# A change to a kernel

A Trainium2 kernel in Tile for eight cores. Each change is traced through the code before it is run; then its result is given, and at the end why.

## The inputs

From the reference program:

~~~python
kernel_name = 'mk_macaron_d1_jaxref_r4_75b678'
_drawn_inputs = setup_float32
def setup_float32(seed: int=0):
    np.random.seed(seed)
    _w = jnp.asarray
    def _L0_attn_setup():
        import jax, jax.numpy as jnp
        import numpy as np
        D_MODEL = 256
        D_K = 256
        B = 4
        T = 512
        key = jax.random.key(0)
        k_x, k_q, k_k, k_v = jax.random.split(key, 4)
        s = 1.0 / np.sqrt(D_MODEL)
        return {'x': jax.random.normal(k_x, (B, T, D_MODEL), dtype=jnp.float32), 'Wq': jax.random.normal(k_q, (D_MODEL, D_K), dtype=jnp.float32) * s, 'Wk': jax.random.normal(k_k, (D_MODEL, D_K), dtype=jnp.float32) * s, 'Wv': jax.random.normal(k_v, (D_MODEL, D_K), dtype=jnp.float32) * s}
    _L0_attn_in = _L0_attn_setup()
    def _L0_ffn_setup():
        import jax, jax.numpy as jnp
        import numpy as np
        BLOCK = 16
        _GRID = jnp.array([0.0, 0.5, 1.0, 1.5, 2.0, 3.0, 4.0, 6.0], dtype=jnp.float32)
        _MID = jnp.array([0.25, 0.75, 1.25, 1.75, 2.5, 3.5, 5.0], dtype=jnp.float32)
        def fp4_quant_dequant(x):
            shape = x.shape
            xb = x.reshape(shape[:-1] + (shape[-1] // BLOCK, BLOCK))
            scale = jnp.max(jnp.abs(xb), axis=-1, keepdims=True) / 6.0
            scale = jnp.maximum(scale, jnp.float32(1e-12))
            xn = xb / scale
            idx = jnp.searchsorted(_MID, jnp.abs(xn))
            q = _GRID[idx] * jnp.sign(xn) * scale
            return q.reshape(shape)
        def fp4_linear(x, w):
            xq = fp4_quant_dequant(x)
            wq = fp4_quant_dequant(w)
            return jnp.einsum('bsk,nk->bsn', xq, wq)
        key = jax.random.key(0)
        k1, k2, k3, k4 = jax.random.split(key, 4)
        H, I = (256, 704)
        x = jax.random.normal(k1, (4, 1024, H), dtype=jnp.float32)
        w_gate = jax.random.normal(k2, (I, H), dtype=jnp.float32) * 0.02
        w_up = jax.random.normal(k3, (I, H), dtype=jnp.float32) * 0.02
        w_down = jax.random.normal(k4, (H, I), dtype=jnp.float32) * 0.02
        return {'x': x, 'w_gate': w_gate, 'w_up': w_up, 'w_down': w_down}
    _L0_ffn_in = _L0_ffn_setup()
    _d = {'L0_attn_x': _L0_attn_in['x'], 'L0_attn_Wq': _L0_attn_in['Wq'], 'L0_attn_Wk': _L0_attn_in['Wk'], 'L0_attn_Wv': _L0_attn_in['Wv'], 'L0_ffn_w_gate': _L0_ffn_in['w_gate'], 'L0_ffn_w_up': _L0_ffn_in['w_up'], 'L0_ffn_w_down': _L0_ffn_in['w_down']}
    _x0 = _d['L0_attn_x']
    _d['L0_attn_x'] = jax.random.normal(jax.random.fold_in(jax.random.key(0), 1), (4, 2048, 256), dtype=_x0.dtype)
    del _x0
    return _d
def setup_float32(seed=0):
    import zlib
    import numpy as np
    out = dict(_drawn_inputs(seed))
    spreads = {}
    factors = {}
    for name, (base, spread) in spreads.items():
        noise = np.random.default_rng([zlib.crc32(name.encode()), seed]).standard_normal(out[name].shape)
        drawn = base * np.exp(spread * noise) if base else spread * noise
        out[name] = jnp.asarray(drawn.astype(out[name].dtype))
    for name, factor in factors.items():
        out[name] = (out[name] * factor).astype(out[name].dtype)
    return out
def setup_inputs():
    return {k: jnp.asarray(v).astype(jnp.bfloat16) for k, v in setup_float32(0).items()}
~~~

## The kernel

This version passes the check below.

~~~python
import numpy as np
import concourse.bass as bass
from concourse import mybir
from concourse.masks import make_identity
F32 = mybir.dt.float32
BF = mybir.dt.bfloat16
F16 = mybir.dt.float16
I16 = mybir.dt.int16
ALU = mybir.AluOpType
ACTF = mybir.ActivationFunctionType
AX = mybir.AxisListType
NT = 8
NU = 4
D = 256
I = 704
NB_X = 16
NB_H = 44
SHIFT = 16384.0
C6 = SHIFT / 6.0
FLOOR = 1e-12 * SHIFT
EPS = 1e-5
GROUPS = [list(range(8))]
def input_shard_spec():
    return {
        "L0_attn_x": (("core_a", "core_b"), None, None),
        "L0_ffn_w_gate": (("core_a", "core_b", "hbm"), None),
        "L0_ffn_w_up": (("core_a", "core_b", "hbm"), None),
        "L0_ffn_w_down": (("core_a", "core_b", "hbm"), None),
    }
def kernel(tc, ins, outs):
    nc = tc.nc
    x = ins["L0_attn_x"]
    out = outs[0]
    with (
        tc.sbuf_pool(name="const", bufs=1) as cp,
        tc.sbuf_pool(name="keep", bufs=1) as kp,
        tc.sbuf_pool(name="work", bufs=3) as wp,
        tc.psum_pool(name="pg", bufs=2) as pg,
        tc.psum_pool(name="pu", bufs=2) as pu,
        tc.psum_pool(name="ptp", bufs=2) as ptp,
        tc.psum_pool(name="pacc", bufs=2) as pacc,
        nc.allow_low_precision(reason="bf16 operands"),
    ):
        pid = nc.partition_id()
        par = pid % 2
        pair = pid // 2
        xin = kp.tile([128, NT, D], BF, name="xin")
        wgu_my = cp.tile([128, 2, 2, 88], BF, name="wgu_my")
        wgu = cp.tile([128, 4, 8, 88], BF, name="wgu")
        wd_my = cp.tile([128, 6, 32], BF, name="wd_my")
        wd = cp.tile([128, 6, 8, 32], BF, name="wd")
        kall = [kp.tile([128, 8, 2, 2, 128], BF, name=f"kall{t}") for t in range(NU)]
        oall = [kp.tile([128, 8, D], BF, name=f"oall{t}") for t in range(NT)]
        kmine = [kp.tile([128, 2, 2, 128], BF, name=f"kmine{t}") for t in range(NU)]
        kpair = [kp.tile([128, 2, 2, 2, 128], BF, name=f"kpair{t}") for t in range(NU)]
        omine = [kp.tile([128, D], BF, name=f"omine{t}") for t in range(NT)]
        x1 = [kp.tile([128, D], F32, name=f"x1_{t}") for t in range(NT)]
        x2 = [kp.tile([128, D], F32, name=f"x2_{t}") for t in range(NT)]
        qT = [kp.tile([128, 2, 128], BF, name=f"qT{t}") for t in range(NT)]
        vv = [kp.tile([128, 2, D + 1], BF, name=f"vv{t}") for t in range(NT)]
        wgu_raw = cp.tile([88, 2, D], BF, name="wgu_raw")
        for g, nm in enumerate(("L0_ffn_w_gate", "L0_ffn_w_up")):
            (nc.scalar, nc.sync)[g].dma_start(out=wgu_raw[:, g, :], in_=ins[nm][:, :])
        xr = x[0, :, :].rearrange("(i h p) d -> h p i d", h=2, p=128)
        for c in range(2):
            nc.sync.dma_start(
                out=xin[:, 4 * c:4 * c + 4, :],
                in_=xr[bass.ds(par, 1), :, 4 * c:4 * c + 4, :].rearrange("o p i d -> (o p) i d"),
            )
        wd_raw = cp.tile([32, I], BF, name="wd_raw")
        nc.scalar.dma_start(out=wd_raw[:], in_=ins["L0_ffn_w_down"][:, :])
        wqkv = cp.tile([128, 3, 2, D], BF, name="wqkv")
        for w_, nm in enumerate(("L0_attn_Wq", "L0_attn_Wk", "L0_attn_Wv")):
            nc.sync.dma_start(out=wqkv[:, w_], in_=ins[nm][:, :].rearrange("(c p) k -> p c k", p=128))
        tri = np.triu(np.ones((128, 128), np.float32))
        m0 = np.concatenate([tri, np.zeros((128, 128), np.float32)], 1)
        m1 = np.concatenate([np.ones((128, 128), np.float32), tri], 1)
        mtab = nc.inline_tensor(np.stack([m0, m1]).astype(np.float32), name="masktab")
        mask = cp.tile([128, 2, 128], BF, name="mask")
        nc.gpsimd.dma_start(
            out=mask[:].rearrange("p a b -> p (a b)"),
            in_=mtab[bass.ds(par, 1), :, :].rearrange("o p f -> (o p) f"),
        )
        ident = cp.tile([128, 128], BF, name="ident")
        make_identity(nc, ident[:])
        pwe = cp.tile([128, 2], F32, name="pwe")
        nc.gpsimd.memset(pwe[:], -0.5)
        for t in range(NT):
            nc.gpsimd.memset(vv[t][:, :, D:D + 1], 1.0)
        nc.gpsimd.memset(wd_my[0:64, 5, :], 0.0)
        def rnd(v, n, eng_add):
            w = wp.tile(list(v.shape), F16, name=f"rnd_a{n}", bufs=1)
            q = wp.tile(list(v.shape), F16, name=f"rnd_q{n}", bufs=1)
            if eng_add is nc.gpsimd:
                nc.gpsimd.tensor_scalar(out=w[:].bitcast(I16), in0=v[:].bitcast(I16), scalar1=1.0,
                                        scalar2=255.0, op0=ALU.mult, op1=ALU.add)
            else:
                nc.vector.tensor_scalar(out=w[:].bitcast(I16), in0=v[:].bitcast(I16), scalar1=255.0,
                                        scalar2=None, op0=ALU.add)
            nc.vector.tensor_scalar(out=q[:].bitcast(I16), in0=w[:].bitcast(I16), scalar1=-512,
                                    scalar2=None, op0=ALU.bitwise_and)
            return q
        def quant_weight(raw, dq, np_, ng, nb, half):
            n = ng * nb
            am = wp.tile([np_, n], F32, name="w_am")
            s = wp.tile([np_, n], F32, name="w_s")
            r = wp.tile([np_, n], F32, name="w_r")
            v = wp.tile([np_, ng * nb * 16], F16, name=f"w_v{nb}", bufs=1)
            nc.vector.tensor_reduce(out=am[:], in_=raw.rearrange("p g (b j) -> p (g b) j", j=16),
                                    op=ALU.max, axis=AX.X, apply_absolute_value=True)
            nc.vector.tensor_scalar(out=s[:], in0=am[:], scalar1=C6, scalar2=FLOOR, op0=ALU.mult, op1=ALU.max)
            nc.vector.reciprocal(out=r[:], in_=s[:])
            for g in range(ng):
                sl = slice(g * nb, (g + 1) * nb)
                ev = slice(g * nb * 16, (g + 1) * nb * 16)
                nc.vector.tensor_tensor(
                    out=v[:, ev].rearrange("p (j b) -> p j b", j=16),
                    in0=raw[:, g, :].rearrange("p (b j) -> p j b", j=16),
                    in1=r[:, sl].unsqueeze(1).broadcast_to([np_, 16, nb]), op=ALU.mult)
            q = rnd(v, f"w{nb}", nc.vector)
            if half:
                nc.vector.tensor_scalar(out=s[:], in0=s[:], scalar1=0.5, scalar2=None, op0=ALU.mult)
            for g in range(ng):
                sl = slice(g * nb, (g + 1) * nb)
                ev = slice(g * nb * 16, (g + 1) * nb * 16)
                nc.vector.tensor_tensor(
                    out=dq[:, g, :].rearrange("p (j b) -> p j b", j=16),
                    in0=q[:, ev].rearrange("p (j b) -> p j b", j=16),
                    in1=s[:, sl].unsqueeze(1).broadcast_to([np_, 16, nb]), op=ALU.mult)
        with tc.collective(
            replica_groups=GROUPS,
            shared_outs=[wgu[:], wd[:], *[k[:] for k in kall], *[o[:] for o in oall]],
            sems=2 + NU + NT,
        ) as cc:
            sem = cc.sems
            wgu_dq = cp.tile([88, 2, D], BF, name="wgu_dq")
            quant_weight(wgu_raw[:], wgu_dq[:], 88, 2, NB_X, False)
            tp = ptp.tile([128, 4, 88], BF, name="tp")
            for g in range(2):
                for c in range(2):
                    nc.tensor.transpose(tp[:, 2 * g + c, :], wgu_dq[:, g, c * 128:(c + 1) * 128], ident[:88, :88])
            nc.scalar.copy(out=wgu_my[:].rearrange("p g c n -> p (g c) n"), in_=tp[:])
            inc = cc.remote_dma_broadcast_einops(
                wgu[:], wgu_my[:].rearrange("p g c n -> p (g c) n"), remote_sem=sem[0], repeat="R p k n -> S p k R n")
            cc.wait_inc(sem[0], inc, acquire=[wgu[:]])
            wd_dq = cp.tile([32, 1, I], BF, name="wd_dq")
            quant_weight(wd_raw[:].unsqueeze(1), wd_dq[:], 32, 1, NB_H, True)
            tp = ptp.tile([128, 6, 32], BF, name="tp")
            for c in range(6):
                lo = c * 128 if c < 5 else I - 128
                nc.tensor.transpose(tp[:, c, :], wd_dq[:, 0, lo:lo + 128], ident[:32, :32])
            nc.scalar.copy(out=wd_my[:, :5, :], in_=tp[:, :5, :])
            nc.scalar.copy(out=wd_my[64:128, 5, :], in_=tp[64:128, 5, :])
            inc = cc.remote_dma_broadcast_einops(
                wd[:], wd_my[:], remote_sem=sem[1], repeat="R p k n -> S p k R n")
            cc.wait_inc(sem[1], inc, acquire=[wd[:]])
            wT = cp.tile([128, 2, 2, D], BF, name="wT")
            for w_ in range(2):
                tp = ptp.tile([128, 2, D], BF, name="tp")
                for c in range(2):
                    for k in range(2):
                        nc.tensor.transpose(tp[:, k, c * 128:(c + 1) * 128],
                                            wqkv[:, w_, c, k * 128:(k + 1) * 128], ident[:])
                nc.scalar.copy(out=wT[:, w_], in_=tp[:])
            amat = cp.tile([128, 2, D], BF, name="amat")
            acc = pacc.tile([128, 2, D], F32, name="acc")
            for c in range(2):
                for k in range(2):
                    nc.tensor.matmul(acc[:, c, :], lhsT=wT[:, 0, k, c * 128:(c + 1) * 128], rhs=wT[:, 1, k, :],
                                     start=(k == 0), stop=(k == 1))
            nc.scalar.copy(out=amat[:], in_=acc[:])
            def stats(n, srcs, tag):
                st = wp.tile([128, n, 6], F32, name=f"st{tag}")
                mv = wp.tile([128, n, 2], F32, name=f"mv{tag}")
                ve = wp.tile([128, n], F32, name=f"ve{tag}")
                rs = wp.tile([128, n], F32, name=f"rs{tag}")
                nm = wp.tile([128, n], F32, name=f"nm{tag}")
                for i in range(n):
                    nc.vector.bn_stats(out=st[:, i, :], in_=srcs[i])
                for i in range(n):
                    nc.vector.bn_aggr(out=mv[:, i, :], in_=st[:, i, :])
                nc.gpsimd.tensor_scalar(out=ve[:], in0=mv[:, :, 1], scalar1=EPS, scalar2=None, op0=ALU.add)
                nc.gpsimd.tensor_tensor(out=rs[:], in0=ve[:], in1=pwe[:, :n], op=ALU.pow)
                nc.vector.scalar_tensor_tensor(out=nm[:], in0=mv[:, :, 0], scalar=-1.0, in1=rs[:],
                                               op0=ALU.mult, op1=ALU.mult)
                return rs, nm
            def fp4(src, n, nb, tag):
                w = nb * 16
                am = wp.tile([128, n, nb], F32, name=f"{tag}_am")
                s = wp.tile([128, n, nb], BF, name=f"{tag}_s")
                r = wp.tile([128, n, nb], BF, name=f"{tag}_r")
                v = wp.tile([128, n, w], F16, name=f"{tag}_v", bufs=2)
                a = wp.tile([128, n, w], F16, name=f"{tag}_a", bufs=2)
                q = wp.tile([128, n, w], F16, name=f"{tag}_q", bufs=2)
                dq = wp.tile([128, n, w], BF, name=f"{tag}_dq", bufs=2)
                v4 = lambda t: t[:].rearrange("p n (j b) -> p n j b", j=16)
                nc.vector.tensor_reduce(out=am[:], in_=src[:].rearrange("p n (j b) -> p n b j", j=16),
                                        op=ALU.max, axis=AX.X, apply_absolute_value=True)
                nc.vector.tensor_scalar(out=s[:], in0=am[:], scalar1=C6, scalar2=FLOOR, op0=ALU.mult, op1=ALU.max)
                nc.vector.reciprocal(out=r[:], in_=s[:])
                nc.vector.tensor_tensor(out=v4(v), in0=v4(src),
                                        in1=r[:].unsqueeze(2).broadcast_to([128, n, 16, nb]), op=ALU.mult)
                for i in range(n):
                    nc.gpsimd.tensor_scalar(out=a[:, i].bitcast(I16), in0=v[:, i].bitcast(I16), scalar1=1.0,
                                            scalar2=255.0, op0=ALU.mult, op1=ALU.add)
                    nc.vector.tensor_scalar(out=q[:, i].bitcast(I16), in0=a[:, i].bitcast(I16), scalar1=-512,
                                            scalar2=None, op0=ALU.bitwise_and)
                    nc.gpsimd.tensor_tensor(
                        out=dq[:, i].rearrange("p (j b) -> p j b", j=16),
                        in0=q[:, i].rearrange("p (j b) -> p j b", j=16),
                        in1=s[:, i].unsqueeze(1).broadcast_to([128, 16, nb]), op=ALU.mult)
                return dq
            class Unit:
                def __init__(self, first, ts):
                    self.first, self.ts, self.n = first, ts, len(ts)
                def src(self, i):
                    return xin[:, self.ts[i], :] if self.first else x2[self.ts[i]][:]
                def a(self):
                    n = self.n
                    rs, nm = stats(n, [self.src(i) for i in range(n)], "f")
                    xc = wp.tile([128, n, D], BF, name="xc")
                    for i in range(n):
                        nc.scalar.activation(xc[:, i].rearrange("p (j b) -> p b j", j=16),
                                             self.src(i).rearrange("p (b j) -> p b j", j=16), ACTF.Identity,
                                             bias=nm[:, i:i + 1], scale=rs[:, i:i + 1])
                    self.xq = fp4(xc, n, NB_X, "x")
                def b(self):
                    self.xT = []
                    for i in range(self.n):
                        tp = ptp.tile([128, 2, 128], BF, name="tp")
                        for c in range(2):
                            nc.tensor.transpose(tp[:, c, :], self.xq[:, i, c * 128:(c + 1) * 128], ident[:])
                        xT = wp.tile([128, 2, 128], BF, name="xT", bufs=6)
                        nc.scalar.copy(out=xT[:], in_=tp[:])
                        self.xT.append(xT)
                def c(self):
                    self.silus = []
                    self.hb = wp.tile([128, self.n, I], BF, name="hb", bufs=2)
                    for i in range(self.n):
                        for hf in range(2):
                            g = pg.tile([128, 512], F32, name="g")
                            u = pu.tile([128, 512], F32, name="u")
                            for w_, dst in ((0, g), (1, u)):
                                for c in range(2):
                                    nc.tensor.matmul(
                                        dst[:, :352], lhsT=self.xT[i][:, c, :],
                                        rhs=wgu[:, 2 * w_ + c].rearrange("p r n -> p (r n)")
                                        .rearrange("p (b j) -> p j b", j=16)[:, 8 * hf:8 * hf + 8, :],
                                        start=(c == 0), stop=(c == 1))
                            sg = wp.tile([128, 352], BF, name="sg")
                            self.silus.append(nc.scalar.activation(sg[:], g[:, :352], ACTF.Silu))
                            nc.vector.tensor_tensor(out=self.hb[:, i, 352 * hf:352 * hf + 352], in0=u[:, :352],
                                                    in1=sg[:], op=ALU.mult)
                def d(self):
                    self.hq = fp4(self.hb, self.n, NB_H, "h")
                def e(self):
                    for i, t in enumerate(self.ts):
                        tp = ptp.tile([128, 6, 128], BF, name="tp")
                        for c in range(6):
                            lo = c * 128 if c < 5 else I - 128
                            nc.tensor.transpose(tp[:, c, :], self.hq[:, i, lo:lo + 128], ident[:])
                        hT = wp.tile([128, 6, 128], BF, name="hT")
                        nc.scalar.copy(out=hT[:], in_=tp[:])
                        acc = pacc.tile([128, 2 * D], F32, name="acc")
                        for c in range(6):
                            nc.tensor.matmul(acc[:, :D], lhsT=hT[:, c, :], rhs=wd[:, c, :, :],
                                             start=(c == 0), stop=(c == 5 and not self.first))
                        if self.first:
                            nc.tensor.matmul(acc[:, :D], lhsT=ident[:], rhs=xin[:, t, :], start=False, stop=True)
                            nc.scalar.copy(out=x1[t][:], in_=acc[:, :D])
                        else:
                            nc.vector.tensor_tensor(out=omine[t][:], in0=acc[:, :D], in1=x2[t][:], op=ALU.add)
                            store(t)
            def prep_attn(u):
                ts = (2 * u, 2 * u + 1)
                rs, nm = stats(2, [x1[t][:] for t in ts], "p")
                xn = wp.tile([128, 2, D], BF, name="xn")
                for i, t in enumerate(ts):
                    nc.scalar.activation(xn[:, i], x1[t][:], ACTF.Identity, bias=nm[:, i:i + 1], scale=rs[:, i:i + 1])
                    tp = ptp.tile([128, 2, 128], BF, name="tp")
                    for c in range(2):
                        nc.tensor.transpose(tp[:, c, :], xn[:, i, c * 128:(c + 1) * 128], ident[:])
                    nc.scalar.copy(out=kmine[u][:, i], in_=tp[:])
                inc = cc.remote_dma_broadcast_einops(
                    kall[u][:].rearrange("p r i c n -> p r (i c n)"), kmine[u][:].rearrange("p i c n -> p (i c n)"),
                    remote_sem=sem[2 + u], repeat="R p n -> S p R n")
                cc.wait_inc(sem[2 + u], inc, acquire=[kall[u][:]])
                nc.sync.dma_start(
                    out=kpair[u][:].rearrange("p h i c n -> p h (i c n)"),
                    in_=kall[u][:].rearrange("p (b h) i c n -> p b h (i c n)", h=2)[:, bass.ds(pair, 1), :, :]
                    .rearrange("p o h m -> p (o h) m"))
                for i, t in enumerate(ts):
                    acc = pacc.tile([128, 2, 128], F32, name="acc")
                    for e in range(2):
                        for c in range(2):
                            nc.tensor.matmul(acc[:, e, :], lhsT=amat[:, c, e * 128:(e + 1) * 128],
                                             rhs=kmine[u][:, i, c, :], start=(c == 0), stop=(c == 1))
                    nc.scalar.copy(out=qT[t][:], in_=acc[:])
            def values(u):
                for i in range(2):
                    t = 2 * u + i
                    acc = pacc.tile([128, 2, D], F32, name="acc")
                    for hh in range(2):
                        for c in range(2):
                            nc.tensor.matmul(acc[:, hh, :], lhsT=kpair[u][:, hh, i, c, :], rhs=wqkv[:, 2, c, :],
                                             start=(c == 0), stop=(c == 1))
                    nc.scalar.copy(out=vv[t][:, :, :D], in_=acc[:])
            def attend(t):
                exps = []
                nkb = 2 * t + 2
                o = pacc.tile([128, 2 * D], F32, name="acc")
                for g0 in range(0, nkb, 4):
                    n = min(4, nkb - g0)
                    pool, nm = ((pg, "g"), (pu, "u"))[(g0 // 4) % 2]
                    s = pool.tile([128, 4, 128], F32, name=nm)
                    for j in range(n):
                        kb = g0 + j
                        for c in range(2):
                            nc.tensor.matmul(s[:, j, :], lhsT=kpair[kb // 4][:, kb % 2, (kb // 2) % 2, c, :],
                                             rhs=qT[t][:, c, :], start=(c == 0), stop=(c == 1))
                    pT = wp.tile([128, 4, 128], BF, name="pT")
                    exps.append(nc.scalar.activation(pT[:, :n, :], s[:, :n, :], ACTF.Exp, scale=1.0 / 16.0))
                    if g0 + n == nkb:
                        nc.gpsimd.tensor_tensor(out=pT[:, n - 2:n, :], in0=pT[:, n - 2:n, :], in1=mask[:], op=ALU.mult)
                    for j in range(n):
                        kb = g0 + j
                        nc.tensor.matmul(o[:, :D + 1], lhsT=pT[:, j, :], rhs=vv[kb // 2][:, kb % 2, :],
                                         start=(kb == 0), stop=(kb == nkb - 1))
                rl = wp.tile([128, 1], F32, name="rl")
                nc.vector.reciprocal(out=rl[:], in_=o[:, D:D + 1])
                nc.vector.scalar_tensor_tensor(out=x2[t][:], in0=o[:, :D], scalar=rl[:], in1=x1[t][:],
                                               op0=ALU.mult, op1=ALU.add)
                return exps
            def store(t):
                inc = cc.remote_dma_broadcast_einops(
                    oall[t][:], omine[t][:], remote_sem=sem[2 + NU + t], repeat="R p n -> S p R n")
                cc.wait_inc(sem[2 + NU + t], inc, acquire=[oall[t][:]])
                ov = out[:, :, :].rearrange("b (t h p) d -> t p b h d", h=2, p=128)
                for h in range(2):
                    nc.sync.dma_start(out=ov[t][:, :, h, :],
                                      in_=oall[t][:].rearrange("p (b h) d -> p b h d", h=2)[:, :, h, :])
            def after(later, earlier):
                for l in later:
                    for e in earlier:
                        tc.add_manual_dep(
                            l.ins if hasattr(l, "ins") and not isinstance(l, mybir.Instruction) else l,
                            (e.ins if hasattr(e, "ins") and not isinstance(e, mybir.Instruction) else e).name,
                            mybir.DependencyInfo(mybir.DependencyClass.NoSync, mybir.DependencyReason.DATA),
                            reason="activation table grouping")
            units = [Unit(True, (2 * u, 2 * u + 1)) for u in range(NU)] + \
                    [Unit(False, (2 * u, 2 * u + 1)) for u in range(NU)]
            attn_at = {3: (0, 1, 2, 3), 5: (4, 5), 6: (6, 7)}
            units[0].a()
            units[0].b()
            for s_ in range(2 * NU + 1):
                exps = []
                if s_ > 0:
                    units[s_ - 1].e()
                    if s_ - 1 < NU:
                        prep_attn(s_ - 1)
                for t in attn_at.get(s_, ()):
                    exps += attend(t)
                after(exps, units[s_ - 1].silus if s_ else [])
                if s_ < 2 * NU:
                    units[s_].c()
                    after(units[s_].silus, exps)
                    units[s_].d()
                if s_ + 1 < 2 * NU:
                    units[s_ + 1].a()
                    units[s_ + 1].b()
                if 0 < s_ <= NU:
                    values(s_ - 1)
~~~

## The check

Each version is built for the chip and then run in the instruction-level simulator with its race detector on. The run must end, and the outputs must be finite and agree with the reference within bounds. A version can fail by a data race, a semaphore race, a deadlock, NaN or inf, wrong values, a read of memory that it has not written, or a refusal by the build. The simulator fills memory that was never written with NaN and refuses most reads of bytes that still belong to an earlier tile. Tile gives a tile its slot at its first write; tiles of one tag take their slots in the order in which the code first writes them, while other ready work may be reordered; a deadlock over slots is found when the kernel is built.

## Change 1, to the kernel above

~~~diff
--- before.py
+++ after.py
@@ -35,15 +35,26 @@
         tc.sbuf_pool(name="const", bufs=1) as cp,
         tc.sbuf_pool(name="keep", bufs=1) as kp,
         tc.sbuf_pool(name="work", bufs=3) as wp,
-        tc.psum_pool(name="pg", bufs=2) as pg,
-        tc.psum_pool(name="pu", bufs=2) as pu,
-        tc.psum_pool(name="ptp", bufs=2) as ptp,
-        tc.psum_pool(name="pacc", bufs=2) as pacc,
+        tc.psum_pool(name="ps", bufs=1) as ps,
         nc.allow_low_precision(reason="bf16 operands"),
     ):
         pid = nc.partition_id()
         par = pid % 2
         pair = pid // 2
+        bank = [ps.tile([128, 512], F32, name=f"bank{i}") for i in range(8)]
+        def ring(views):
+            state = [0]
+            def take():
+                v = views[state[0] % len(views)]
+                state[0] += 1
+                return v
+            return take
+        take_g = ring([bank[i][:, :] for i in (0, 1)])
+        take_u = ring([bank[i][:, :] for i in (2, 3)])
+        take_tph = ring([bank[i][:, :384].bitcast(BF) for i in (4, 5)])
+        take_tpx = ring([bank[i][:, 384:].bitcast(BF) for i in (4, 5)])
+        take_acc = ring([bank[i][:, 256 * h:256 * h + 256] for h in (0, 1) for i in (6, 7)])
+        take_o = ring([bank[i][:, :D + 1] for i in (6, 7)])
         xin = kp.tile([128, NT, D], BF, name="xin")
         wgu_my = cp.tile([128, 2, 2, 88], BF, name="wgu_my")
         wgu = cp.tile([128, 4, 8, 88], BF, name="wgu")
@@ -135,17 +146,17 @@
             sem = cc.sems
             wgu_dq = cp.tile([88, 2, D], BF, name="wgu_dq")
             quant_weight(wgu_raw[:], wgu_dq[:], 88, 2, NB_X, False)
-            tp = ptp.tile([128, 4, 88], BF, name="tp")
+            tp = take_tph()[:, :352].rearrange("p (c n) -> p c n", c=4)
             for g in range(2):
                 for c in range(2):
                     nc.tensor.transpose(tp[:, 2 * g + c, :], wgu_dq[:, g, c * 128:(c + 1) * 128], ident[:88, :88])
-            nc.scalar.copy(out=wgu_my[:].rearrange("p g c n -> p (g c) n"), in_=tp[:])
+            nc.scalar.copy(out=wgu_my[:].rearrange("p g c n -> p (g c) n"), in_=tp)
             inc = cc.remote_dma_broadcast_einops(
                 wgu[:], wgu_my[:].rearrange("p g c n -> p (g c) n"), remote_sem=sem[0], repeat="R p k n -> S p k R n")
             cc.wait_inc(sem[0], inc, acquire=[wgu[:]])
             wd_dq = cp.tile([32, 1, I], BF, name="wd_dq")
             quant_weight(wd_raw[:].unsqueeze(1), wd_dq[:], 32, 1, NB_H, True)
-            tp = ptp.tile([128, 6, 32], BF, name="tp")
+            tp = take_tph()[:, :192].rearrange("p (c n) -> p c n", c=6)
             for c in range(6):
                 lo = c * 128 if c < 5 else I - 128
                 nc.tensor.transpose(tp[:, c, :], wd_dq[:, 0, lo:lo + 128], ident[:32, :32])
@@ -156,19 +167,19 @@
             cc.wait_inc(sem[1], inc, acquire=[wd[:]])
             wT = cp.tile([128, 2, 2, D], BF, name="wT")
             for w_ in range(2):
-                tp = ptp.tile([128, 2, D], BF, name="tp")
+                tp = take_tph()[:, :512].rearrange("p (c n) -> p c n", c=2)
                 for c in range(2):
                     for k in range(2):
                         nc.tensor.transpose(tp[:, k, c * 128:(c + 1) * 128],
                                             wqkv[:, w_, c, k * 128:(k + 1) * 128], ident[:])
-                nc.scalar.copy(out=wT[:, w_], in_=tp[:])
+                nc.scalar.copy(out=wT[:, w_], in_=tp)
             amat = cp.tile([128, 2, D], BF, name="amat")
-            acc = pacc.tile([128, 2, D], F32, name="acc")
             for c in range(2):
+                acc = take_acc()
                 for k in range(2):
-                    nc.tensor.matmul(acc[:, c, :], lhsT=wT[:, 0, k, c * 128:(c + 1) * 128], rhs=wT[:, 1, k, :],
+                    nc.tensor.matmul(acc, lhsT=wT[:, 0, k, c * 128:(c + 1) * 128], rhs=wT[:, 1, k, :],
                                      start=(k == 0), stop=(k == 1))
-            nc.scalar.copy(out=amat[:], in_=acc[:])
+                nc.scalar.copy(out=amat[:, c], in_=acc)
             def stats(n, srcs, tag):
                 st = wp.tile([128, n, 6], F32, name=f"st{tag}")
                 mv = wp.tile([128, n, 2], F32, name=f"mv{tag}")
@@ -218,7 +229,7 @@
                 def a(self):
                     n = self.n
                     rs, nm = stats(n, [self.src(i) for i in range(n)], "f")
-                    xc = wp.tile([128, n, D], BF, name="xc")
+                    xc = wp.tile([128, n, D], BF, name="xc", bufs=3)
                     for i in range(n):
                         nc.scalar.activation(xc[:, i].rearrange("p (j b) -> p b j", j=16),
                                              self.src(i).rearrange("p (b j) -> p b j", j=16), ACTF.Identity,
@@ -227,19 +238,19 @@
                 def b(self):
                     self.xT = []
                     for i in range(self.n):
-                        tp = ptp.tile([128, 2, 128], BF, name="tp")
+                        tp = take_tpx().rearrange("p (c n) -> p c n", c=2)
                         for c in range(2):
                             nc.tensor.transpose(tp[:, c, :], self.xq[:, i, c * 128:(c + 1) * 128], ident[:])
                         xT = wp.tile([128, 2, 128], BF, name="xT", bufs=6)
-                        nc.scalar.copy(out=xT[:], in_=tp[:])
+                        nc.scalar.copy(out=xT[:], in_=tp)
                         self.xT.append(xT)
                 def c(self):
                     self.silus = []
                     self.hb = wp.tile([128, self.n, I], BF, name="hb", bufs=2)
                     for i in range(self.n):
                         for hf in range(2):
-                            g = pg.tile([128, 512], F32, name="g")
-                            u = pu.tile([128, 512], F32, name="u")
+                            g = take_g()
+                            u = take_u()
                             for w_, dst in ((0, g), (1, u)):
                                 for c in range(2):
                                     nc.tensor.matmul(
@@ -255,21 +266,21 @@
                     self.hq = fp4(self.hb, self.n, NB_H, "h")
                 def e(self):
                     for i, t in enumerate(self.ts):
-                        tp = ptp.tile([128, 6, 128], BF, name="tp")
+                        tp = take_tph().rearrange("p (c n) -> p c n", c=6)
                         for c in range(6):
                             lo = c * 128 if c < 5 else I - 128
                             nc.tensor.transpose(tp[:, c, :], self.hq[:, i, lo:lo + 128], ident[:])
                         hT = wp.tile([128, 6, 128], BF, name="hT")
-                        nc.scalar.copy(out=hT[:], in_=tp[:])
-                        acc = pacc.tile([128, 2 * D], F32, name="acc")
+                        nc.scalar.copy(out=hT[:], in_=tp)
+                        acc = take_acc()
                         for c in range(6):
-                            nc.tensor.matmul(acc[:, :D], lhsT=hT[:, c, :], rhs=wd[:, c, :, :],
+                            nc.tensor.matmul(acc, lhsT=hT[:, c, :], rhs=wd[:, c, :, :],
                                              start=(c == 0), stop=(c == 5 and not self.first))
                         if self.first:
-                            nc.tensor.matmul(acc[:, :D], lhsT=ident[:], rhs=xin[:, t, :], start=False, stop=True)
-                            nc.scalar.copy(out=x1[t][:], in_=acc[:, :D])
+                            nc.tensor.matmul(acc, lhsT=ident[:], rhs=xin[:, t, :], start=False, stop=True)
+                            nc.scalar.copy(out=x1[t][:], in_=acc)
                         else:
-                            nc.vector.tensor_tensor(out=omine[t][:], in0=acc[:, :D], in1=x2[t][:], op=ALU.add)
+                            nc.vector.tensor_tensor(out=omine[t][:], in0=acc, in1=x2[t][:], op=ALU.add)
                             store(t)
             def prep_attn(u):
                 ts = (2 * u, 2 * u + 1)
@@ -277,10 +288,10 @@
                 xn = wp.tile([128, 2, D], BF, name="xn")
                 for i, t in enumerate(ts):
                     nc.scalar.activation(xn[:, i], x1[t][:], ACTF.Identity, bias=nm[:, i:i + 1], scale=rs[:, i:i + 1])
-                    tp = ptp.tile([128, 2, 128], BF, name="tp")
+                    tp = take_tpx().rearrange("p (c n) -> p c n", c=2)
                     for c in range(2):
                         nc.tensor.transpose(tp[:, c, :], xn[:, i, c * 128:(c + 1) * 128], ident[:])
-                    nc.scalar.copy(out=kmine[u][:, i], in_=tp[:])
+                    nc.scalar.copy(out=kmine[u][:, i], in_=tp)
                 inc = cc.remote_dma_broadcast_einops(
                     kall[u][:].rearrange("p r i c n -> p r (i c n)"), kmine[u][:].rearrange("p i c n -> p (i c n)"),
                     remote_sem=sem[2 + u], repeat="R p n -> S p R n")
@@ -290,29 +301,28 @@
                     in_=kall[u][:].rearrange("p (b h) i c n -> p b h (i c n)", h=2)[:, bass.ds(pair, 1), :, :]
                     .rearrange("p o h m -> p (o h) m"))
                 for i, t in enumerate(ts):
-                    acc = pacc.tile([128, 2, 128], F32, name="acc")
+                    acc = take_acc().rearrange("p (e n) -> p e n", e=2)
                     for e in range(2):
                         for c in range(2):
                             nc.tensor.matmul(acc[:, e, :], lhsT=amat[:, c, e * 128:(e + 1) * 128],
                                              rhs=kmine[u][:, i, c, :], start=(c == 0), stop=(c == 1))
-                    nc.scalar.copy(out=qT[t][:], in_=acc[:])
+                    nc.scalar.copy(out=qT[t][:], in_=acc)
             def values(u):
                 for i in range(2):
                     t = 2 * u + i
-                    acc = pacc.tile([128, 2, D], F32, name="acc")
                     for hh in range(2):
+                        acc = take_acc()
                         for c in range(2):
-                            nc.tensor.matmul(acc[:, hh, :], lhsT=kpair[u][:, hh, i, c, :], rhs=wqkv[:, 2, c, :],
+                            nc.tensor.matmul(acc, lhsT=kpair[u][:, hh, i, c, :], rhs=wqkv[:, 2, c, :],
                                              start=(c == 0), stop=(c == 1))
-                    nc.scalar.copy(out=vv[t][:, :, :D], in_=acc[:])
+                        nc.scalar.copy(out=vv[t][:, hh, :D], in_=acc)
             def attend(t):
                 exps = []
                 nkb = 2 * t + 2
-                o = pacc.tile([128, 2 * D], F32, name="acc")
+                o = take_o()
                 for g0 in range(0, nkb, 4):
                     n = min(4, nkb - g0)
-                    pool, nm = ((pg, "g"), (pu, "u"))[(g0 // 4) % 2]
-                    s = pool.tile([128, 4, 128], F32, name=nm)
+                    s = (take_g, take_u)[(g0 // 4) % 2]().rearrange("p (j q) -> p j q", j=4)
                     for j in range(n):
                         kb = g0 + j
                         for c in range(2):
@@ -350,23 +360,27 @@
             units = [Unit(True, (2 * u, 2 * u + 1)) for u in range(NU)] + \
                     [Unit(False, (2 * u, 2 * u + 1)) for u in range(NU)]
             attn_at = {3: (0, 1, 2, 3), 5: (4, 5), 6: (6, 7)}
-            units[0].a()
-            units[0].b()
+            for u in range(NU):
+                units[u].a()
+                if u == 0:
+                    units[u].b()
             for s_ in range(2 * NU + 1):
                 exps = []
-                if s_ > 0:
-                    units[s_ - 1].e()
-                    if s_ - 1 < NU:
-                        prep_attn(s_ - 1)
+                if 1 < s_ <= NU + 1:
+                    values(s_ - 2)
                 for t in attn_at.get(s_, ()):
                     exps += attend(t)
                 after(exps, units[s_ - 1].silus if s_ else [])
+                if NU <= s_ + 1 < 2 * NU:
+                    units[s_ + 1].a()
                 if s_ < 2 * NU:
                     units[s_].c()
                     after(units[s_].silus, exps)
+                if s_ > 0:
+                    units[s_ - 1].e()
+                if s_ < 2 * NU:
                     units[s_].d()
                 if s_ + 1 < 2 * NU:
-                    units[s_ + 1].a()
                     units[s_ + 1].b()
                 if 0 < s_ <= NU:
-                    values(s_ - 1)
+                    prep_attn(s_ - 1)
~~~

### Trace

1. The hunks in order.
- Pools: `pg`, `pu`, `ptp` and `pacc` become pool `ps`, with eight F32 tiles `bank0..7` of [128, 512] and six rings of views.
- Weight transposes: `take_tph` views on banks 4 and 5.
- `amat`: one `take_acc` view and one copy per `c`.
- `a()`: `xc` gets `bufs=3`.
- `b()` and `prep_attn` transposes: `take_tpx`. `c()`: `take_g`, `take_u`. `e()`: `take_tph`, `take_acc`.
- `prep_attn` scores operand: `take_acc`. `values`: one `take_acc` and one copy per `hh`. `attend`: `take_o`, with scores in `take_g`/`take_u`.
- Main loop: `a()` of units 0-3 moves up front, `a()` of 4-7 moves before `c()`, `e()` moves after `c()`, `values` comes one trip later, and `prep_attn` comes last.

2. Space. Each bank tile is 512*4 = 2048 bytes, one PSUM bank; eight fill the 16 KiB per partition. No other PSUM pool remains. The default `bufs` of `work` is already 3, so `xc` does not grow.

3. View shapes. `bank[i][:, :384].bitcast(BF)` gives 768 bf16 elements. `e()` needs 6*128 = 768, `wT` needs 512, the gate/up block 352, the down block 192. `bank[i][:, 384:].bitcast(BF)` gives 256 = 2*128, starting at byte 1536, so tph and tpx do not share bytes. `take_acc` halves are 256 F32: `[128, D]` or 2*128. `take_o` is 257 columns, 1028 bytes, inside one bank. Scores are 4*128 = 512. The list comprehension runs `h` outermost: 6 low, 7 low, 6 high, 7 high. All shapes fit and no output crosses a bank.

4. Engine legality. The readers of these views are `nc.scalar.copy`, `nc.scalar.activation` and VectorE operations. No GpSimd operand is a bank view: the mask multiply works on `pT` in SBUF. In `nc.vector.tensor_tensor(out=omine[t][:], in0=acc, in1=x2[t][:]...)` only one input is PSUM. The bf16 outputs in PSUM are written by transposes with even, unit-step runs starting on 4-byte boundaries, the form in which the Trainium skill's PSUM page says each element lands at its own address.

5. Do reads in the new loop follow their writes? By trips:
- s_=0: c0, d0, b1.
- s_=1: c1, e0 (writes x1[0,1]), d1, b2, prep_attn(0), which reads x1[0,1] and writes kpair[0], qT[0,1].
- s_=2: `if 1 < s_ <= NU + 1` gives values(0); c2, e1, d2, b3, prep_attn(1).
- s_=3: values(1); attend(0..3) needs kb up to 7, so kpair[0..1], vv[0..3], qT[0..3], x1[0..3]: all written. Then a4 reads x2[0,1], just written; c3, e2, d3, b4, prep_attn(2).
- s_=4: values(2); a5 reads x2[2,3]; c4, e3, d4, b5, prep_attn(3).
- s_=5: values(3); attend(4,5) needs kb up to 11, kpair[2], vv[5]: present. a6 reads x2[4,5]; c5, e4, d5, b6.
- s_=6: attend(6,7) needs kpair[3], vv[7], qT[7]: present. a7, c6, e5, d6, b7.
- s_=7: c7, e6, d7. s_=8: e7.
Every tile is stored once, in e4..e7. The ones column of `vv` is set by the unchanged memset, and the copies touch only `:D`.

6. Slots of `x_dq`, `bufs=2`. Up front the code writes dq0, then b0 reads it, then dq1, dq2, dq3. dq2 takes dq0's slot after b0. dq3 needs dq1's slot, but the reader of dq1 is `units[1].b()` at the end of trip 0, later in the code than dq3's write. Is this a cycle? b1 needs dq1, a tpx view on bank 4 or 5, and an xT slot. Earlier users of banks 4 and 5 are the weight transposes and b0. Its xT tiles are the third and fourth of six. Nothing in a3 writes any of these. dq3's write can therefore wait while c0, d0 and b1 proceed as other ready work, and no tile of tag `x_dq` must be written between them. b1's four transposes free dq1, then dq3 gets its slot. No cycle appears.

7. Other tags around that stall. `x_q3` needs q1, freed by dq1's multiplies; `x_v3` needs v1, freed by GpSimd's a1; `x_a3` needs a1, freed by q1's write. `x_s`, `x_r`, `x_am`, `xc`, `rsf` and `nmf` have three slots, and unit 3 takes unit 0's, whose readers do not depend on dq3. The h tags used by d0 are separate names. Later, a4 at s_=3 comes after b2 and b3; a5 comes after b4. xT for b3 takes unit 0's two, read by c0.

8. `hb` and `h_dq`, two slots each. c(s) writes hb(s), d(s) reads it; e(s) reads h_dq(s) before d(s+1). At most two hb tiles are live, since c(s+1) follows d(s). This closes.

9. Manual edges. At s_=3 the exps come after unit 2's silus (c2, trip 2), and unit 3's silus come after the exps. At s_=5 and s_=6 the silus are c4's and c5's. All edges run forward in code order. a4 depends on the exps through x2, and c3 does not wait on a4 by data. No loop forms.

10. Accumulation groups in shared banks. The PSUM page of the Trainium skill says a `first_mm` matmul clears the bits of the whole 2 KiB bank over the quadrants written. Could a group be open when another starts in its bank? `attend` holds `o` open in bank 6 or 7 across several score blocks, and inside its loop only `take_g` and `take_u` are drawn, banks 0-3. In `e()` six or seven matmuls are consecutive. `values`, `amat` and the qT part close each pair before the next start. In code order no two groups overlap.

11. Could reordering break that? Example: values(0) waits for kpair[0] in bank 6 high while e1's group in bank 6 low is ready. If nothing held them, a start of one in the middle of the other would drop a partial sum. All these views belong to one tile per bank, and Tile keeps bank-level dependencies within a tensor, with two TensorE instructions in queue order. That keeps code order for same-bank matmuls. For `o` the bytes also overlap both halves: columns 0..256 touch low columns and column 256, the first of high, so even byte tracking orders it. The low/high pair rests on the bank rule alone.

12. Bank conflicts. ScalarE reading tph in bank 4 while TensorE writes tpx in bank 4 is a same-bank pair of two engines in one tensor, which that rule serializes. The same holds for a copy out of bank 6 low beside a matmul into bank 6 high. Banks 4 and 5 hold only bf16 transposes, which never accumulate, so cleared bits there do no harm.

13. Semaphores. `sems=2 + NU + NT` is unchanged; each of `sem[2 + u]` and `sem[2 + NU + t]` still has one broadcast and one `cc.wait_inc`. prep_attn runs u = 0..3 and store t = 0..7 in the same relative order as before on every core. No buffer among `kmine`, `kall`, `omine` and `oall` is reused.

14. Weighing. The order of producers, the shapes and the semaphores close. The two risks are the dq3 slot inversion, which closes because b1 depends on nothing behind dq3, and the half-bank `take_acc` groups, the riskiest new access, closed by each half being a view of one `bank` tile whose same-bank accesses keep code order. The forecast is a pass, with the remainder of doubt on that half-bank ordering.

Verdict before the run: it passes the check (chance of passing: 80 in 100).

### Result

The version passed the check.

## Why change 1 passed

A near version read memory that it had not written, or went out of bounds:

~~~text
concourse.bass_interp.WorkerFailure: Worker process crashed during simulation: 2 (exit code 1), 4 (exit code 1), 6 (exit code 1)
Worker 2 raised RuntimeError: Attempt to read data for sbuf tensor vv2_180 (id: 65) accessed memory that's partially uninitialized
(The other workers' errors are in this exception's `raised`, and on stderr.)
~~~

From that version to this one:

~~~diff
--- before.py
+++ after.py
@@ -367,4 +367,6 @@
             for s_ in range(2 * NU + 1):
                 exps = []
+                if 1 < s_ <= NU + 1:
+                    values(s_ - 2)
                 for t in attn_at.get(s_, ()):
                     exps += attend(t)
@@ -383,4 +385,2 @@
                 if 0 < s_ <= NU:
                     prep_attn(s_ - 1)
-                if 1 < s_ <= NU + 1:
-                    values(s_ - 2)
~~~

The place most easily broken is the order of `values` and `attend`. Change 1 moves `prep_attn(s_ - 1)` to the end of the trip and delays `values` to `values(s_ - 2)`, placed above `for t in attn_at.get(s_, ()):`. `attend(2)` and `attend(3)` run in trip 3 and read `vv[kb // 2]` for kb up to 5 and 7, so `vv[2]` and `vv[3]`. Those come from `values(1)`, which runs at the top of trip 3, after `prep_attn(1)` in trip 2 has loaded `kpair[1]`. In the same way `values(3)` at the top of trip 5 precedes `attend(6)` and `attend(7)` in trip 6.

The near version has the same two lines at the bottom of the trip. There `values(1)` follows trip 3's attention, so `attend(2)` reads `vv[2]` when only its ones column has been set by `nc.gpsimd.memset(vv[t][:, :, D:D + 1], 1.0)`. The message says exactly that: `vv2_180` "partially uninitialized". Tile orders a read after writes that the code places before it; it cannot supply a write placed later. That rule follows from the code and the message. The PSUM half-bank views gave right values in this run as well. Each is a view of one `bank` tile, which serializes accesses of two different engines to the bank; two TensorE accesses get queue order only, in the order of the code, so no start falls inside an open group of the other half.

On a chip. No chip run of this version is shown, and a pass in the simulator leaves that open.

The trace in hindsight. The forecast was right. Step 5 decided it: it placed values(1) before attend(0..3) and counted kb up to 7, which is the very order the near version lacks. Step 14, however, ranked the dq3 slot and the half-bank groups as the main risks and did not name this order, which it counted as closed, among them.

Step 7 holds: the up-front `units[u].a()` calls put unit 3 fourth for the three-slot f and x tags, and the xT ring has six slots, two per unit, so b3 takes unit 0's two.

Step 11 holds in "That keeps code order for same-bank matmuls": two TensorE instructions get queue order only, which for one bank of one tile is the order of the code. Its example has the halves reversed. Counting the `take_acc` draws, `e()` of unit 1 takes the high halves of banks 6 and 7, and `values(0)` takes both high halves and then both low halves.

The pass settles the doubts of steps 6 and 11 for the build and simulator.

To carry over. When a producer and its consumer are both moved in a software-pipelined loop, write out per trip which indices each has produced and read, and check the position inside the trip as well as the trip number.
